# DLRM tower: first-layer weights loaded once with per-place side factors, pad clearing moved to the scalar engine, group schedule and second low split re-timed

A Trainium2 kernel in raw Bass, reviewed for correctness before it was run.

## The reference

~~~python
import numpy as np
import jax
import jax.numpy as jnp
def _softmax(x, axis=-1):
    return jax.nn.softmax(x, axis=axis)
def _gelu(x):
    return jax.nn.gelu(x, approximate=True)
def _silu(x):
    return jax.nn.silu(x)
def _sigmoid(x):
    return jax.nn.sigmoid(x)
def _layernorm(x, axis=-1, eps=1e-05):
    m = jnp.mean(x, axis=axis, keepdims=True)
    v = jnp.var(x, axis=axis, keepdims=True)
    return (x - m) / jnp.sqrt(v + eps)
def _scatter_add(tgt, idx, src, axis=0):
    return tgt.at[idx].add(src)
def _segment_sum(src, seg, n):
    return jax.ops.segment_sum(src, seg, n)
kernel_name = 'mk_dlrm_tower_d1_rec_r8_24401c'
def setup_inputs(seed: int=0):
    np.random.seed(seed)
    _w = jnp.asarray
    def _rec_inputs():
        import jax
        import jax.numpy as jnp
        _tk = jax.random.key(seed)
        dense_ctx = jax.random.normal(jax.random.fold_in(_tk, 190), (2048, 16), jnp.float32)
        ids = jnp.stack([jax.random.randint(jax.random.fold_in(_tk, 200 + f), (2048,), 0, v, jnp.int32) for f, v in enumerate([1250, 1000, 1250, 1250, 1250, 1250, 125000, 12500, 1000, 1250, 12500, 1250, 1000, 1250, 12500, 12500, 12500, 1000, 1000, 1250, 1000, 1250, 1000, 1250, 1000, 1250, 1250])], axis=1)
        tbl_0 = 0.05 * jax.random.normal(jax.random.fold_in(_tk, 500 + 0), (1250, 128), jnp.float32)
        tbl_1 = 0.05 * jax.random.normal(jax.random.fold_in(_tk, 500 + 1), (1000, 128), jnp.float32)
        tbl_2 = 0.05 * jax.random.normal(jax.random.fold_in(_tk, 500 + 2), (1250, 128), jnp.float32)
        tbl_3 = 0.05 * jax.random.normal(jax.random.fold_in(_tk, 500 + 3), (1250, 128), jnp.float32)
        tbl_4 = 0.05 * jax.random.normal(jax.random.fold_in(_tk, 500 + 4), (1250, 128), jnp.float32)
        tbl_5 = 0.05 * jax.random.normal(jax.random.fold_in(_tk, 500 + 5), (1250, 128), jnp.float32)
        tbl_6 = 0.05 * jax.random.normal(jax.random.fold_in(_tk, 500 + 6), (125000, 128), jnp.float32)
        tbl_7 = 0.05 * jax.random.normal(jax.random.fold_in(_tk, 500 + 7), (12500, 128), jnp.float32)
        tbl_8 = 0.05 * jax.random.normal(jax.random.fold_in(_tk, 500 + 8), (1000, 128), jnp.float32)
        tbl_9 = 0.05 * jax.random.normal(jax.random.fold_in(_tk, 500 + 9), (1250, 128), jnp.float32)
        tbl_10 = 0.05 * jax.random.normal(jax.random.fold_in(_tk, 500 + 10), (12500, 128), jnp.float32)
        tbl_11 = 0.05 * jax.random.normal(jax.random.fold_in(_tk, 500 + 11), (1250, 128), jnp.float32)
        tbl_12 = 0.05 * jax.random.normal(jax.random.fold_in(_tk, 500 + 12), (1000, 128), jnp.float32)
        tbl_13 = 0.05 * jax.random.normal(jax.random.fold_in(_tk, 500 + 13), (1250, 128), jnp.float32)
        tbl_14 = 0.05 * jax.random.normal(jax.random.fold_in(_tk, 500 + 14), (12500, 128), jnp.float32)
        tbl_15 = 0.05 * jax.random.normal(jax.random.fold_in(_tk, 500 + 15), (12500, 128), jnp.float32)
        tbl_16 = 0.05 * jax.random.normal(jax.random.fold_in(_tk, 500 + 16), (12500, 128), jnp.float32)
        tbl_17 = 0.05 * jax.random.normal(jax.random.fold_in(_tk, 500 + 17), (1000, 128), jnp.float32)
        tbl_18 = 0.05 * jax.random.normal(jax.random.fold_in(_tk, 500 + 18), (1000, 128), jnp.float32)
        tbl_19 = 0.05 * jax.random.normal(jax.random.fold_in(_tk, 500 + 19), (1250, 128), jnp.float32)
        tbl_20 = 0.05 * jax.random.normal(jax.random.fold_in(_tk, 500 + 20), (1000, 128), jnp.float32)
        tbl_21 = 0.05 * jax.random.normal(jax.random.fold_in(_tk, 500 + 21), (1250, 128), jnp.float32)
        tbl_22 = 0.05 * jax.random.normal(jax.random.fold_in(_tk, 500 + 22), (1000, 128), jnp.float32)
        tbl_23 = 0.05 * jax.random.normal(jax.random.fold_in(_tk, 500 + 23), (1250, 128), jnp.float32)
        tbl_24 = 0.05 * jax.random.normal(jax.random.fold_in(_tk, 500 + 24), (1000, 128), jnp.float32)
        tbl_25 = 0.05 * jax.random.normal(jax.random.fold_in(_tk, 500 + 25), (1250, 128), jnp.float32)
        tbl_26 = 0.05 * jax.random.normal(jax.random.fold_in(_tk, 500 + 26), (1250, 128), jnp.float32)
        _rk = jax.random.fold_in(_tk, 7)
        W_top1 = 0.0521996 * jax.random.normal(jax.random.fold_in(_tk, 801), (367, 512), jnp.float32)
        W_top2 = 0.0441942 * jax.random.normal(jax.random.fold_in(_tk, 802), (512, 256), jnp.float32)
        W_top3 = 0.0625 * jax.random.normal(jax.random.fold_in(_tk, 803), (256, 1), jnp.float32)
        b_top1 = jnp.zeros((512,), jnp.float32)
        b_top2 = jnp.zeros((256,), jnp.float32)
        return (dense_ctx, ids, tbl_0, tbl_1, tbl_2, tbl_3, tbl_4, tbl_5, tbl_6, tbl_7, tbl_8, tbl_9, tbl_10, tbl_11, tbl_12, tbl_13, tbl_14, tbl_15, tbl_16, tbl_17, tbl_18, tbl_19, tbl_20, tbl_21, tbl_22, tbl_23, tbl_24, tbl_25, tbl_26, W_top1, b_top1, W_top2, b_top2, W_top3)
    dense_ctx, ids, tbl_0, tbl_1, tbl_2, tbl_3, tbl_4, tbl_5, tbl_6, tbl_7, tbl_8, tbl_9, tbl_10, tbl_11, tbl_12, tbl_13, tbl_14, tbl_15, tbl_16, tbl_17, tbl_18, tbl_19, tbl_20, tbl_21, tbl_22, tbl_23, tbl_24, tbl_25, tbl_26, W_top1, b_top1, W_top2, b_top2, W_top3 = _rec_inputs()
    def _L0_rec_setup():
        import jax, jax.numpy as jnp
        import numpy as np
        NUM_FEATURES = 27
        EMBED_DIM = 128
        BATCH = 4096
        key = jax.random.key(seed)
        inputs = jax.random.normal(key, (BATCH, NUM_FEATURES, EMBED_DIM), dtype=jnp.float32)
        return {'inputs': inputs}
    _L0_rec_all = _L0_rec_setup()
    _L0_rec_in = {k: v for k, v in _L0_rec_all.items() if k in ()}
    del _L0_rec_all
    return {'dense_ctx': dense_ctx, 'ids': ids, 'tbl_0': tbl_0, 'tbl_1': tbl_1, 'tbl_2': tbl_2, 'tbl_3': tbl_3, 'tbl_4': tbl_4, 'tbl_5': tbl_5, 'tbl_6': tbl_6, 'tbl_7': tbl_7, 'tbl_8': tbl_8, 'tbl_9': tbl_9, 'tbl_10': tbl_10, 'tbl_11': tbl_11, 'tbl_12': tbl_12, 'tbl_13': tbl_13, 'tbl_14': tbl_14, 'tbl_15': tbl_15, 'tbl_16': tbl_16, 'tbl_17': tbl_17, 'tbl_18': tbl_18, 'tbl_19': tbl_19, 'tbl_20': tbl_20, 'tbl_21': tbl_21, 'tbl_22': tbl_22, 'tbl_23': tbl_23, 'tbl_24': tbl_24, 'tbl_25': tbl_25, 'tbl_26': tbl_26, 'W_top1': W_top1, 'b_top1': b_top1, 'W_top2': W_top2, 'b_top2': b_top2, 'W_top3': W_top3}
def reference(dense_ctx, ids, tbl_0, tbl_1, tbl_2, tbl_3, tbl_4, tbl_5, tbl_6, tbl_7, tbl_8, tbl_9, tbl_10, tbl_11, tbl_12, tbl_13, tbl_14, tbl_15, tbl_16, tbl_17, tbl_18, tbl_19, tbl_20, tbl_21, tbl_22, tbl_23, tbl_24, tbl_25, tbl_26, W_top1, b_top1, W_top2, b_top2, W_top3):
    import jax
    import jax.numpy as jnp
    def _L0_rec_ref(inputs):
        import jax, jax.numpy as jnp
        import numpy as np
        NUM_FEATURES = 27
        EMBED_DIM = 128
        BATCH = 4096
        interactions = jnp.einsum('bnd,bmd->bnm', inputs, inputs)
        n = inputs.shape[1]
        i, j = jnp.triu_indices(n, k=1)
        return interactions[:, i, j]
    e = jnp.stack([tbl_0[ids[:, 0]], tbl_1[ids[:, 1]], tbl_2[ids[:, 2]], tbl_3[ids[:, 3]], tbl_4[ids[:, 4]], tbl_5[ids[:, 5]], tbl_6[ids[:, 6]], tbl_7[ids[:, 7]], tbl_8[ids[:, 8]], tbl_9[ids[:, 9]], tbl_10[ids[:, 10]], tbl_11[ids[:, 11]], tbl_12[ids[:, 12]], tbl_13[ids[:, 13]], tbl_14[ids[:, 14]], tbl_15[ids[:, 15]], tbl_16[ids[:, 16]], tbl_17[ids[:, 17]], tbl_18[ids[:, 18]], tbl_19[ids[:, 19]], tbl_20[ids[:, 20]], tbl_21[ids[:, 21]], tbl_22[ids[:, 22]], tbl_23[ids[:, 23]], tbl_24[ids[:, 24]], tbl_25[ids[:, 25]], tbl_26[ids[:, 26]]], axis=1)
    z = _L0_rec_ref(e)
    z = z.reshape(z.shape[0], -1)
    h = jnp.concatenate([z, dense_ctx], axis=1)
    h = jnp.maximum(h @ W_top1 + b_top1, 0.0)
    h = jnp.maximum(h @ W_top2 + b_top2, 0.0)
    y = h @ W_top3
    return y
_drawn_inputs = setup_inputs
def setup_inputs(seed=0):
    import zlib
    import numpy as np
    out = dict(_drawn_inputs(seed))
    spreads = {'b_top1': (0.0, 0.1), 'b_top2': (0.0, 0.1)}
    factors = {}
    for name, (base, spread) in spreads.items():
        noise = np.random.default_rng([zlib.crc32(name.encode()), seed]).standard_normal(out[name].shape)
        drawn = base * np.exp(spread * noise) if base else spread * noise
        out[name] = jnp.asarray(drawn.astype(out[name].dtype))
    for name, factor in factors.items():
        out[name] = (out[name] * factor).astype(out[name].dtype)
    return out
~~~

## The kernel before

This version passed the check below.

~~~python
from contextlib import ExitStack
import numpy as np
import concourse.bass as bass
from concourse import mybir
P = 128
FEATURES = 27
DIM = 128
BATCH = 2048
CTX = 16
HID1, HID2 = 512, 256
TILES = BATCH // P
GROUP = 2
GROUPS = TILES // GROUP
WIDE = GROUP * P
QUAD = 32
QUADS = P // QUAD
SLOT = 7
UNIT_SETS = 8
UNIT = UNIT_SETS * QUADS
UNITS = WIDE // UNIT
SMALL_ROWS = 1000
CHUNKS = 8
ROWS_P = SMALL_ROWS // CHUNKS
SMALL = 8
RAW = 3
LARGE = FEATURES - SMALL
TURNS = (LARGE + 3) // 4
GROUP_TURNS = SMALL // 2 + GROUP * TURNS
PER_BANK = GROUP_TURNS // 2
CTX_AT = P - QUAD
def turn_slots(k):
    return min(4, LARGE - 4 * k)
STEPS = [("tile", 0, 0), ("layer1", 0), ("tile", 0, 1), ("small", 4), ("layer1", 1), ("tile", 0, 2),
         ("tile", 0, 3), ("small", 6), ("layer1", 2), ("tile", 0, 4), ("layer1", 3),
         ("unit", 0), ("layer2", 0), ("unit", 1), ("tile", 1, 0), ("unit", 2), ("tile", 1, 1),
         ("layer2", 1), ("tile", 1, 2), ("unit", 3), ("tile", 1, 3), ("layer3",), ("tile", 1, 4),
         ("unit", 4), ("unit", 5), ("next small", 0), ("unit", 6), ("unit", 7), ("next small", 2)]
ORDER = [("small", 0), ("small", 2)] + [step for step in STEPS if step[0] in ("small", "tile")]
TILE_UNITS = UNITS // GROUP
def small_turn(k):
    return ORDER.index(("small", k - k % 2))
def tile_turn(s, k):
    return ORDER.index(("tile", s, k))
def tower(nc, ids, ids_small, large_tables, small_tables, ctx_t, w1_upper, w1_lower, b1, w2, b2, w3, out):
    fp32, fp32r, int32 = mybir.dt.float32, mybir.dt.float32r, mybir.dt.int32
    ACT = mybir.ActivationFunctionType
    ALU = mybir.AluOpType
    with ExitStack() as stack:
        def sb(name, shape, dt=fp32):
            return stack.enter_context(nc.sbuf_tensor(name, shape, dt))
        def sem(name):
            return stack.enter_context(nc.semaphore(name))
        ids_sb = sb("ids_sb", [P, TILES * LARGE], int32)
        ids_now = sb("ids_now", [P, GROUP, LARGE], int32)
        rows = sb("rows", [P, GROUP, LARGE, DIM])
        side = sb("side", [P, BATCH])
        ids_row = sb("ids_row", [SMALL, WIDE], fp32r)
        picks = sb("picks", [SMALL, SMALL, P], fp32r)
        row_no = sb("row_no", [P, CHUNKS])
        raw = sb("raw", [P, RAW, 2, HID1])
        row_int = sb("row_int", [P, CHUNKS], int32)
        table_h = sb("table_h", [P, SMALL, CHUNKS, DIM], fp32r)
        table_l = sb("table_l", [P, SMALL, CHUNKS, DIM], fp32r)
        onehot = sb("onehot", [P, 2, CHUNKS, WIDE], fp32r)
        emb = sb("emb", [P, WIDE, QUAD])
        inter = sb("inter", [P, SLOT, WIDE])
        inter_h = sb("inter_h", [P, SLOT, WIDE], fp32r)
        inter_l = sb("inter_l", [P, SLOT, WIDE], fp32r)
        hid1 = sb("hid1", [P, HID1 // P, WIDE])
        hid2 = sb("hid2", [P, HID2 // P, WIDE])
        raw_table = emb[:, :, :].rearrange("p b f -> p (b f)").rearrange("p (n c) -> p n c", n=SMALL)
        w2_sb = sb("w2_sb", [P, HID1 // P, HID2])
        low_h = [hid1[:, i * 2:(i + 1) * 2, :].rearrange("p m b -> p (m b)") for i in range(2)]
        w1_sb = sb("w1_sb", [P, SLOT, HID1], fp32r)
        w3_sb = sb("w3_sb", [P, HID2 // P])
        b1_sb = sb("b1_sb", [P, HID1 // P])
        b2_sb = sb("b2_sb", [P, HID2 // P])
        ident = sb("ident", [P, P])
        y_sb = sb("y_sb", [P, TILES])
        ps_t = [stack.enter_context(nc.psum_tensor(f"ps_t{i}", [P, 4 * P], fp32)) for i in range(2)]
        ps_g = [stack.enter_context(nc.psum_tensor(f"ps_g{i}", [P, UNIT_SETS, P], fp32)) for i in range(2)]
        ps_h = stack.enter_context(nc.psum_tensor("ps_h", [P, 2, WIDE], fp32))
        ps_i = stack.enter_context(nc.psum_tensor("ps_i", [P, 2, WIDE], fp32))
        ids_in = sem("ids_in")
        ids_staged = sem("ids_staged")
        pool_passed = sem("pool_passed")
        ids_small_in = sem("ids_small_in")
        ctx_in = sem("ctx_in")
        weights_in = sem("weights_in")
        table_in = [sem(f"table_in_{n}") for n in range(SMALL)]
        table_high = sem("table_high")
        table_split = sem("table_split")
        w1_in = [sem(f"w1_in_{j}") for j in range(SLOT)]
        w1_high = sem("w1_high")
        w1_split = sem("w1_split")
        const_zero = sem("const_zero")
        const_made = sem("const_made")
        pads_zero = sem("pads_zero")
        picks_made = sem("picks_made")
        row_no_made = sem("row_no_made")
        low_made = sem("low_made")
        ids_row_ready = sem("ids_row_ready")
        ids_spread = sem("ids_spread")
        onehot_ready = [sem(f"onehot_ready_{i}") for i in range(2)]
        onehot_used = [sem(f"onehot_used_{i}") for i in range(2)]
        rows_in = [[sem(f"rows_in_{s}_{k}") for k in range(TURNS)] for s in range(GROUP)]
        transposed = sem("transposed")
        turn_out = [sem(f"turn_out_{i}") for i in range(2)]
        unit_done = sem("unit_done")
        unit_out_act = sem("unit_out_act")
        unit_out_dve = sem("unit_out_dve")
        inter_high = sem("inter_high")
        inter_low = sem("inter_low")
        layer1_done = sem("layer1_done")
        layer1_out = sem("layer1_out")
        layer2_done = sem("layer2_done")
        layer2_out = sem("layer2_out")
        layer3_done = sem("layer3_done")
        layer3_out = sem("layer3_out")
        out_stored = sem("out_stored")
        def copy_blocks(copy, u, which, done):
            for j in which:
                for q in range(QUADS):
                    n = min(SLOT, FEATURES - q * SLOT)
                    to = inter[QUAD * q:QUAD * (q + 1), 0:n, u * UNIT:(u + 1) * UNIT]
                    last = copy(to.rearrange("p m (c b) -> p b c m", b=QUADS)[:, j],
                                ps_g[u % 2][QUAD * j:QUAD * (j + 1), :,
                                            j * FEATURES + q * SLOT:j * FEATURES + q * SLOT + n])
            last.then_inc(done, 1)
        def hidden(c, final):
            return (ps_i if final and c % 2 else ps_h)[:, c % 2, :]
        block = stack.enter_context(nc.Block())
        @block.sync
        def _(sp):
            sp.dma_start(ids_sb[:, :], ids).then_inc(ids_in, 16)
            sp.dma_start(side[0:SMALL, :].bitcast(int32), ids_small).then_inc(ids_small_in, 16)
            for n in range(SMALL):
                sp.dma_start(raw_table[0:ROWS_P, n, :], small_tables[n].rearrange("(p c) d -> p (c d)", c=CHUNKS)
                             ).then_inc(table_in[n], 16)
            for copy in range(2):
                sp.dma_start(side[CTX_AT + copy * CTX:CTX_AT + (copy + 1) * CTX, :], ctx_t).then_inc(ctx_in, 16)
            sp.dma_start(w2_sb[:, :, :], w2).then_inc(weights_in, 16)
            sp.dma_start(b1_sb[:, :], b1).then_inc(weights_in, 16)
            sp.dma_start(b2_sb[:, :], b2).then_inc(weights_in, 16)
            sp.dma_start(w3_sb[:, :], w3).then_inc(weights_in, 16)
            for j in range(SLOT):
                if j >= RAW:
                    sp.wait_ge(w1_split, j + 1 - RAW)
                sp.dma_start(raw[:, j % RAW, 0, :], w1_upper[:, j, :]).then_inc(w1_in[j], 16)
                sp.dma_start(raw[:, j % RAW, 1, :], w1_lower[:, j, :]).then_inc(w1_in[j], 16)
            sp.wait_ge(layer3_out, GROUPS + 1)
            sp.dma_start(out, y_sb[:, :]).then_inc(out_stored, 16)
            sp.wait_ge(out_stored, 16)
        @block.gpsimd
        def _(pool):
            def gather_tile(indices, s):
                for i in range(LARGE):
                    nc.gpsimd.indirect_dma_start(
                        rows[:, s, i, :], None, large_tables[i],
                        bass.IndirectOffsetOnAxis(ap=indices[:, i:i + 1], axis=0),
                    ).then_inc(rows_in[s][i // 4], 16)
            nc.gpsimd.memset(ident[:, :], 0.0).then_inc(const_zero, 1)
            nc.gpsimd.memset(hid1[0:SMALL, :, :], 0.0).then_inc(const_zero, 1)
            pool.wait_ge(const_zero, 2)
            nc.gpsimd.affine_select(out=ident[:, :], in_=ident[:, :], compare_op=ALU.not_equal, fill=1.0,
                                    base=0, pattern=[[-1, P]], channel_multiplier=1).then_inc(const_made, 1)
            block_of = hid1[0:SMALL, :, :].rearrange("p c d -> p (c d)").rearrange("p (k d) -> p k d", k=SMALL)
            nc.gpsimd.affine_select(out=block_of, in_=block_of, compare_op=ALU.not_equal, fill=1.0,
                                    base=0, pattern=[[-1, SMALL], [0, P]], channel_multiplier=1).then_inc(const_made, 1)
            nc.gpsimd.iota(row_int[:, :], pattern=[[1, CHUNKS]], base=0,
                           channel_multiplier=CHUNKS).then_inc(const_made, 1)
            pool.wait_ge(ids_in, 16)
            for s in range(GROUP):
                gather_tile(ids_sb[:, s * LARGE:(s + 1) * LARGE], s)
            with pool.Fori(1, GROUPS) as g:
                for s in range(GROUP):
                    pool.wait_ge(transposed, (g - 1) * (GROUP * TURNS) + (s + 1) * TURNS)
                    pool.sem_inc(pool_passed, 1)
                    nc.gpsimd.tensor_copy(ids_now[:, s, :], ids_sb[:, bass.ds(g * (GROUP * LARGE) + s * LARGE, LARGE)]
                                          ).then_inc(ids_staged, 1)
                    pool.wait_ge(ids_staged, (g - 1) * GROUP + (s + 1))
                    pool.sem_inc(pool_passed, 1)
                    gather_tile(ids_now[:, s, :], s)
        @block.tensor
        def _(pe):
            def spread_ids(k, g):
                for i in range(2):
                    last = nc.tensor.matmul(ps_i[:, i, :], picks[:, k + i, :], ids_row[:, :], start=True, stop=True)
                last.then_inc(ids_spread, 1)
            def look_up_small(k, g):
                turn = small_turn(k)
                pe.wait_ge(onehot_ready[k % 2], g * (SMALL // 2) + (k // 2 + 1))
                if k % 2 == 1 and k + 1 < SMALL:
                    spread_ids(k + 1, g)
                if k % 2 == 0:
                    pe.wait_ge(turn_out[turn % 2], g * PER_BANK + (turn // 2 + 1))
                to = ps_t[turn % 2][:, (k % 2) * WIDE:(k % 2 + 1) * WIDE]
                for c in range(CHUNKS):
                    for part in (table_h, table_l):
                        last = nc.tensor.matmul(to, part[0:ROWS_P, k, c, :], onehot[0:ROWS_P, k % 2, c, :],
                                                start=(c == 0 and part is table_h),
                                                stop=(c == CHUNKS - 1 and part is table_l))
                last.then_inc(onehot_used[k % 2], 1)
            def transpose(s, k, g):
                turn = tile_turn(s, k)
                pe.wait_ge(rows_in[s][k], (g + 1) * (16 * turn_slots(k)))
                pe.wait_ge(turn_out[turn % 2], g * PER_BANK + (turn // 2 + 1))
                for i in range(turn_slots(k)):
                    last = nc.tensor.transpose(ps_t[turn % 2][:, i * P:(i + 1) * P], rows[:, s, 4 * k + i, :],
                                               ident[:, :])
                last.then_inc(transposed, 1)
            def layer1(c, g, final=False):
                pe.wait_ge(inter_high, (g + 1) * GROUP)
                if c == 0:
                    pe.wait_ge(layer3_out, g + 1)
                elif not final:
                    pe.wait_ge(layer1_out, g * (HID1 // P) + c)
                elif c >= 2:
                    pe.wait_ge(layer1_out, g * (HID1 // P) + (c - 1))
                for part in (inter_h, inter_l):
                    if part is inter_l:
                        pe.wait_ge(inter_low, (g + 1) * GROUP)
                    for j in range(SLOT):
                        last = nc.tensor.matmul(hidden(c, final), w1_sb[:, j, c * P:(c + 1) * P], part[:, j, :],
                                                start=(j == 0 and part is inter_h),
                                                stop=(j == SLOT - 1 and part is inter_l))
                last.then_inc(layer1_done, 1)
            def layer2(c, g, final=False):
                if c == 0:
                    pe.wait_ge(layer1_out, g * (HID1 // P) + (HID1 // P - 1 if final else HID1 // P))
                elif not final:
                    pe.wait_ge(layer2_out, g * (HID2 // P) + c)
                for j in range(HID1 // P):
                    if j == HID1 // P - 1 and c == 0 and final:
                        pe.wait_ge(layer1_out, (g + 1) * (HID1 // P))
                    last = nc.tensor.matmul(hidden(c, final), w2_sb[:, j, c * P:(c + 1) * P], hid1[:, j, :],
                                            start=(j == 0), stop=(j == HID1 // P - 1))
                last.then_inc(layer2_done, 1)
            def layer3(g):
                pe.wait_ge(layer2_out, (g + 1) * (HID2 // P))
                for s in range(GROUP):
                    for j in range(HID2 // P):
                        last = nc.tensor.matmul(ps_h[:, 0, s:s + 1], hid2[:, j, s * P:(s + 1) * P], w3_sb[:, j:j + 1],
                                                start=(j == 0), stop=(j == HID2 // P - 1))
                last.then_inc(layer3_done, 1)
            def multiply(u, g):
                pe.wait_ge(unit_out_act, g * UNITS + (u + 1))
                pe.wait_ge(unit_out_dve, g * UNITS + (u + 1))
                for c in range(UNIT_SETS):
                    b = u * UNIT + c * QUADS
                    last = nc.tensor.matmul(
                        ps_g[u % 2][:, c, 0:QUADS * FEATURES].rearrange("p (b f) -> p b f", b=QUADS),
                        emb[:, b:b + QUADS, :].rearrange("p b f -> p (b f)"),
                        emb[:, b:b + QUADS, 0:FEATURES], start=True, stop=True)
                last.then_inc(unit_done, 1)
            def embeddings_whole(turns, g):
                pe.wait_ge(turn_out[0], g * PER_BANK + ((turns + 1) // 2 + 1))
                pe.wait_ge(turn_out[1], g * PER_BANK + (turns // 2 + 1))
            def look_up_pair(k, g):
                for i in (k, k + 1):
                    look_up_small(i, g)
            def group(g, first=False, final=False):
                for kind, *which in STEPS:
                    if kind == "tile":
                        transpose(*which, g)
                    elif kind == "small":
                        if first:
                            pe.wait_ge(table_split, which[0] + 2)
                        look_up_pair(*which, g)
                        if not final and which[0] == SMALL - 2:
                            pe.wait_ge(ids_row_ready, g + 2)
                            spread_ids(0, g + 1)
                    elif kind == "unit":
                        if which[0] == 0:
                            embeddings_whole(tile_turn(1, 0), g)
                        if which[0] == TILE_UNITS:
                            embeddings_whole(GROUP_TURNS, g)
                        multiply(*which, g)
                    elif kind == "next small" and not final:
                        look_up_pair(*which, g + 1)
                    elif kind == "layer1" and not first:
                        layer1(*which, g - 1)
                    elif kind == "layer2" and not first:
                        layer2(*which, g - 1)
                    elif kind == "layer3" and not first:
                        layer3(g - 1)
            pe.wait_ge(const_made, 3)
            pe.wait_ge(picks_made, 1)
            pe.wait_ge(ids_row_ready, 1)
            spread_ids(0, 0)
            for k in range(4):
                pe.wait_ge(table_split, k + 1)
                look_up_small(k, 0)
            pe.wait_ge(pads_zero, 1)
            group(0, first=True)
            pe.wait_ge(w1_split, SLOT)
            pe.wait_ge(weights_in, 16 * 4)
            with pe.Fori(1, GROUPS - 1) as g:
                group(g)
            group(GROUPS - 1, final=True)
            for c in range(HID1 // P):
                layer1(c, GROUPS - 1, final=True)
            for c in range(HID2 // P):
                layer2(c, GROUPS - 1, final=True)
            layer3(GROUPS - 1)
        @block.scalar
        def _(act):
            def copy_small(k, g):
                turn = small_turn(k)
                act.wait_ge(onehot_used[1], g * (SMALL // 2) + (k // 2 + 2))
                nc.scalar.copy(emb[:, :, LARGE + k:LARGE + k + 2], ps_t[turn % 2][:, :].rearrange("p (f b) -> p b f", f=2)
                               ).then_inc(turn_out[turn % 2], 1)
            def copy_tile(s, k, g):
                turn, n = tile_turn(s, k), turn_slots(k)
                act.wait_ge(transposed, g * (GROUP * TURNS) + (s * TURNS + k + 1))
                nc.scalar.copy(emb[:, s * P:(s + 1) * P, 4 * k:4 * k + n],
                               ps_t[turn % 2][:, 0:n * P].rearrange("p (f b) -> p b f", f=n)
                               ).then_inc(turn_out[turn % 2], 1)
            def layer1_act(c, g, final=False):
                act.wait_ge(layer1_done, g * (HID1 // P) + (c + 1))
                nc.scalar.activation(hid1[:, c, :], hidden(c, final), ACT.Relu, bias=b1_sb[:, c:c + 1]
                                     ).then_inc(layer1_out, 1)
            def layer2_act(c, g, final=False):
                act.wait_ge(layer2_done, g * (HID2 // P) + (c + 1))
                nc.scalar.activation(hid2[:, c, :], hidden(c, final), ACT.Relu, bias=b2_sb[:, c:c + 1]
                                     ).then_inc(layer2_out, 1)
            def layer3_act(g):
                act.wait_ge(layer3_done, g + 1)
                nc.scalar.copy(y_sb[:, bass.ds(g * GROUP, GROUP)], ps_h[:, 0, 0:GROUP]).then_inc(layer3_out, 1)
            def split_high(s, g):
                act.wait_ge(unit_out_act, g * UNITS + ((s + 1) * TILE_UNITS + 2))
                act.wait_ge(unit_out_dve, g * UNITS + ((s + 1) * TILE_UNITS + 2))
                nc.scalar.copy(inter_h[:, :, s * P:(s + 1) * P], inter[:, :, s * P:(s + 1) * P]).then_inc(inter_high, 1)
            def high_weights(j):
                act.wait_ge(w1_in[j], 32)
                nc.scalar.copy(w1_sb[:, j, :], raw[:, j % RAW, 0, :])
                if j >= 2:
                    act.wait_ge(w1_split, j - 1)
                nc.scalar.copy(low_h[j % 2].bitcast(fp32r), raw[:, j % RAW, 1, :]).then_inc(w1_high, 1)
            def group(g, first=False, final=False):
                for kind, *which in STEPS:
                    if kind == "tile":
                        copy_tile(*which, g)
                    elif kind == "small":
                        copy_small(*which, g)
                    elif kind == "unit":
                        u = which[0]
                        act.wait_ge(unit_done, g * UNITS + (u + 1))
                        if u == 0:
                            nc.scalar.copy(inter[CTX_AT:P, SLOT - 1, :], side[CTX_AT:P, bass.ds(g * WIDE, WIDE)])
                        copy_blocks(nc.scalar.copy, u, (2, 3), unit_out_act)
                        if first:
                            for j in range(2 * u, min(2 * u + 2, SLOT)):
                                high_weights(j)
                        if u == TILE_UNITS:
                            split_high(0, g)
                        if u == UNITS - 1:
                            if not final:
                                copy_small(0, g + 1)
                            split_high(1, g)
                    elif kind == "next small" and which[0] == 2 and not final:
                        copy_small(2, g + 1)
                    elif kind == "layer1" and not first:
                        layer1_act(*which, g - 1)
                    elif kind == "layer2" and not first:
                        layer2_act(*which, g - 1)
                    elif kind == "layer3" and not first:
                        layer3_act(g - 1)
            act.sem_inc(unit_out_act, 2)
            act.sem_inc(turn_out[0], 1)
            act.sem_inc(turn_out[1], 1)
            act.sem_inc(layer3_out, 1)
            for n in range(SMALL):
                act.wait_ge(table_in[n], 16)
                nc.scalar.copy(table_h[0:ROWS_P, n, :, :].rearrange("p c d -> p (c d)"), raw_table[0:ROWS_P, n, :]
                               ).then_inc(table_high, 1)
            act.wait_ge(ctx_in, 32)
            act.wait_ge(table_split, SMALL)
            for k in (0, 2):
                copy_small(k, 0)
            group(0, first=True)
            act.wait_ge(weights_in, 16 * 4)
            with act.Fori(1, GROUPS - 1) as g:
                group(g)
            group(GROUPS - 1, final=True)
            for c in range(HID1 // P):
                layer1_act(c, GROUPS - 1, final=True)
            for c in range(HID2 // P):
                layer2_act(c, GROUPS - 1, final=True)
            layer3_act(GROUPS - 1)
        @block.vector
        def _(dve):
            def cast_ids(g):
                nc.vector.tensor_copy(ids_row[:, :], side[0:SMALL, bass.ds(g * WIDE, WIDE)].bitcast(int32)
                                      ).then_inc(ids_row_ready, 1)
            def compare(k, g):
                dve.wait_ge(ids_spread, g * (SMALL // 2) + (k // 2 + 1))
                dve.wait_ge(onehot_used[k % 2], g * (SMALL // 2) + (k // 2 + 1))
                nc.vector.tensor_tensor(
                    onehot[0:ROWS_P, k % 2, :, :],
                    ps_i[0:ROWS_P, k % 2, :].unsqueeze(1).to_broadcast([ROWS_P, CHUNKS, WIDE]),
                    row_no[0:ROWS_P, :].unsqueeze(2).to_broadcast([ROWS_P, CHUNKS, WIDE]),
                    ALU.is_equal).then_inc(onehot_ready[k % 2], 1)
            def split_table(n):
                dve.wait_ge(table_high, n + 1)
                high = table_h[0:ROWS_P, n, :, :].rearrange("p c d -> p (c d)").bitcast(fp32)
                nc.vector.tensor_tensor(table_l[0:ROWS_P, n, :, :].rearrange("p c d -> p (c d)"),
                                        raw_table[0:ROWS_P, n, :], high, ALU.subtract).then_inc(table_split, 1)
            def split_weights(j):
                dve.wait_ge(w1_high, j + 1)
                low = raw[:, j % RAW, 1, :]
                nc.vector.tensor_tensor(low, low, low_h[j % 2], ALU.subtract
                                        ).then_inc(low_made, 1)
                dve.wait_ge(low_made, j + 1)
                nc.vector.tensor_tensor(w1_sb[:, j, :], w1_sb[:, j, :].bitcast(fp32), low, ALU.add
                                        ).then_inc(w1_split, 1)
            def split_low(s, g):
                dve.wait_ge(inter_high, g * GROUP + (s + 1))
                part = slice(s * P, (s + 1) * P)
                nc.vector.tensor_tensor(inter_l[:, :, part], inter[:, :, part], inter_h[:, :, part].bitcast(fp32),
                                        ALU.subtract).then_inc(inter_low, 1)
            def group(g, first=False, final=False):
                for k in range(4, SMALL):
                    compare(k, g)
                if not final:
                    cast_ids(g + 1)
                    for k in range(2):
                        compare(k, g + 1)
                for u in range(UNITS):
                    dve.wait_ge(unit_done, g * UNITS + (u + 1))
                    copy_blocks(nc.vector.tensor_copy, u, (0, 1), unit_out_dve)
                    if first:
                        for j in range(2 * u, min(2 * u + 2, SLOT)):
                            split_weights(j)
                    if u == TILE_UNITS:
                        split_low(0, g)
                    if u == TILE_UNITS + 1 and not final:
                        for k in range(2, 4):
                            compare(k, g + 1)
                split_low(1, g)
            dve.sem_inc(onehot_used[0], 1)
            dve.sem_inc(onehot_used[1], 1)
            dve.sem_inc(unit_out_dve, 2)
            dve.wait_ge(const_made, 3)
            nc.vector.tensor_copy(picks[:, :, :], hid1[0:SMALL, :, :].rearrange("p c d -> p (c d)")
                                  .rearrange("p (k d) -> p k d", k=SMALL)).then_inc(picks_made, 1)
            nc.vector.tensor_copy(row_no[:, :], row_int[:, :]).then_inc(row_no_made, 1)
            dve.wait_ge(ids_small_in, 16)
            cast_ids(0)
            dve.wait_ge(row_no_made, 1)
            for k in range(2):
                compare(k, 0)
            for n in range(SMALL):
                split_table(n)
            dve.wait_ge(table_split, SMALL)
            nc.vector.memset(emb[:, :, FEATURES:QUAD], 0.0).then_inc(pads_zero, 1)
            for k in range(2, 4):
                compare(k, 0)
            group(0, first=True)
            with dve.Fori(1, GROUPS - 1) as g:
                group(g)
            group(GROUPS - 1, final=True)
def spread_rows(w_top1, order):
    upper = np.zeros((P, SLOT, HID1), w_top1.dtype)
    lower = np.zeros((P, SLOT, HID1), w_top1.dtype)
    place = np.argsort(order)
    first, second = (place[i] for i in np.triu_indices(FEATURES, k=1))
    n, m = np.minimum(first, second), np.maximum(first, second)
    upper[QUAD * (m // SLOT) + n, m % SLOT] = w_top1[:len(first)]
    lower[QUAD * (n // SLOT) + m, n % SLOT] = w_top1[:len(first)]
    upper[CTX_AT:CTX_AT + CTX, SLOT - 1] = w_top1[len(first):]
    lower[CTX_AT + CTX:P, SLOT - 1] = w_top1[len(first):]
    return upper, lower
def kernel(**inputs):
    import concourse.bacc as bacc
    from concourse.bass_utils import run_bass_kernel_spmd
    nc = bacc.Bacc("TRN2", target_bir_lowering=False, num_devices=1)
    arrays = {}
    def dram(name, a):
        arrays[name] = a = np.ascontiguousarray(a)
        return nc.dram_tensor(name, a.shape, mybir.dt.from_np(a.dtype), kind="ExternalInput").ap()
    x = {name: np.asarray(a) for name, a in inputs.items()}
    tables = [x[f"tbl_{f}"] for f in range(FEATURES)]
    small = [f for f in range(FEATURES) if len(tables[f]) == SMALL_ROWS]
    large = [f for f in range(FEATURES) if len(tables[f]) != SMALL_ROWS]
    upper, lower = spread_rows(x["W_top1"], large + small)
    out = nc.dram_tensor("y", (BATCH, 1), mybir.dt.float32, kind="ExternalOutput").ap()
    by_tile = x["ids"].reshape(P, TILES, FEATURES)
    tower(
        nc,
        dram("ids", by_tile[:, :, large].reshape(P, TILES * LARGE)),
        dram("ids_small", by_tile[:, :, small].transpose(2, 1, 0).reshape(SMALL, BATCH)),
        [dram(f"tbl_{f}", tables[f]) for f in large],
        [dram(f"tbl_{f}", tables[f]) for f in small],
        dram("dense_ctx", x["dense_ctx"].reshape(P, TILES, CTX).transpose(2, 1, 0).reshape(CTX, BATCH)),
        dram("w1_upper", upper),
        dram("w1_lower", lower),
        dram("b1", x["b_top1"].reshape(HID1 // P, P).T),
        dram("w2", x["W_top2"].reshape(HID1 // P, P, HID2).transpose(1, 0, 2)),
        dram("b2", x["b_top2"].reshape(HID2 // P, P).T),
        dram("w3", x["W_top3"].reshape(HID2 // P, P).T),
        out.rearrange("(p t) o -> p (t o)", p=P),
    )
    results = run_bass_kernel_spmd(nc, [arrays], core_ids=[0]).results[0]
    return results["y"]
~~~

## The change

The change halves the first-layer weight traffic. One symmetric weight array is loaded, and a per-partition table of signs and masks makes each place hold either the rounded weight or its remainder, with one ScalarE and one VectorE instruction per slot. Clearing the embedding pads moves from VectorE to ScalarE. The step list is reordered so that first-layer, transpose and gram work interleave more evenly, and the second half's low split runs after the next group's first comparison so that VectorE delivers one-hots sooner.

~~~diff
--- before.py
+++ after.py
@@ -21,28 +21,28 @@
 SMALL_ROWS = 1000
 CHUNKS = 8
 ROWS_P = SMALL_ROWS // CHUNKS
 SMALL = 8
-RAW = 3
+RAW = 4
 LARGE = FEATURES - SMALL
 TURNS = (LARGE + 3) // 4
 GROUP_TURNS = SMALL // 2 + GROUP * TURNS
 PER_BANK = GROUP_TURNS // 2
 CTX_AT = P - QUAD
 def turn_slots(k):
     return min(4, LARGE - 4 * k)
-STEPS = [("tile", 0, 0), ("layer1", 0), ("tile", 0, 1), ("small", 4), ("layer1", 1), ("tile", 0, 2),
-         ("tile", 0, 3), ("small", 6), ("layer1", 2), ("tile", 0, 4), ("layer1", 3),
-         ("unit", 0), ("layer2", 0), ("unit", 1), ("tile", 1, 0), ("unit", 2), ("tile", 1, 1),
-         ("layer2", 1), ("tile", 1, 2), ("unit", 3), ("tile", 1, 3), ("layer3",), ("tile", 1, 4),
-         ("unit", 4), ("unit", 5), ("next small", 0), ("unit", 6), ("unit", 7), ("next small", 2)]
+STEPS = [("tile", 0, 0), ("tile", 0, 1), ("layer1", 0), ("small", 4), ("tile", 0, 2), ("layer1", 1),
+         ("tile", 0, 3), ("small", 6), ("tile", 0, 4), ("layer1", 2), ("unit", 0), ("layer1", 3),
+         ("tile", 1, 0), ("unit", 1), ("layer2", 0), ("tile", 1, 1), ("unit", 2), ("tile", 1, 2),
+         ("layer2", 1), ("tile", 1, 3), ("unit", 3), ("tile", 1, 4), ("layer3",), ("unit", 4),
+         ("unit", 5), ("next small", 0), ("unit", 6), ("unit", 7), ("next small", 2)]
 ORDER = [("small", 0), ("small", 2)] + [step for step in STEPS if step[0] in ("small", "tile")]
 TILE_UNITS = UNITS // GROUP
 def small_turn(k):
     return ORDER.index(("small", k - k % 2))
 def tile_turn(s, k):
     return ORDER.index(("tile", s, k))
-def tower(nc, ids, ids_small, large_tables, small_tables, ctx_t, w1_upper, w1_lower, b1, w2, b2, w3, out):
+def tower(nc, ids, ids_small, large_tables, small_tables, ctx_t, w1, w1_sides, b1, w2, b2, w3, out):
     fp32, fp32r, int32 = mybir.dt.float32, mybir.dt.float32r, mybir.dt.int32
     ACT = mybir.ActivationFunctionType
     ALU = mybir.AluOpType
     with ExitStack() as stack:
@@ -56,9 +56,10 @@
         side = sb("side", [P, BATCH])
         ids_row = sb("ids_row", [SMALL, WIDE], fp32r)
         picks = sb("picks", [SMALL, SMALL, P], fp32r)
         row_no = sb("row_no", [P, CHUNKS])
-        raw = sb("raw", [P, RAW, 2, HID1])
+        raw = sb("raw", [P, RAW, HID1])
+        sides = sb("sides", [P, 2, SLOT])
         row_int = sb("row_int", [P, CHUNKS], int32)
         table_h = sb("table_h", [P, SMALL, CHUNKS, DIM], fp32r)
         table_l = sb("table_l", [P, SMALL, CHUNKS, DIM], fp32r)
         onehot = sb("onehot", [P, 2, CHUNKS, WIDE], fp32r)
@@ -69,14 +70,14 @@
         hid1 = sb("hid1", [P, HID1 // P, WIDE])
         hid2 = sb("hid2", [P, HID2 // P, WIDE])
         raw_table = emb[:, :, :].rearrange("p b f -> p (b f)").rearrange("p (n c) -> p n c", n=SMALL)
         w2_sb = sb("w2_sb", [P, HID1 // P, HID2])
-        low_h = [hid1[:, i * 2:(i + 1) * 2, :].rearrange("p m b -> p (m b)") for i in range(2)]
         w1_sb = sb("w1_sb", [P, SLOT, HID1], fp32r)
         w3_sb = sb("w3_sb", [P, HID2 // P])
         b1_sb = sb("b1_sb", [P, HID1 // P])
         b2_sb = sb("b2_sb", [P, HID2 // P])
         ident = sb("ident", [P, P])
+        zero = sb("zero", [P, 1])
         y_sb = sb("y_sb", [P, TILES])
         ps_t = [stack.enter_context(nc.psum_tensor(f"ps_t{i}", [P, 4 * P], fp32)) for i in range(2)]
         ps_g = [stack.enter_context(nc.psum_tensor(f"ps_g{i}", [P, UNIT_SETS, P], fp32)) for i in range(2)]
         ps_h = stack.enter_context(nc.psum_tensor("ps_h", [P, 2, WIDE], fp32))
@@ -84,9 +85,9 @@
         ids_in = sem("ids_in")
         ids_staged = sem("ids_staged")
         pool_passed = sem("pool_passed")
         ids_small_in = sem("ids_small_in")
-        ctx_in = sem("ctx_in")
+        ctx_sides_in = sem("ctx_sides_in")
         weights_in = sem("weights_in")
         table_in = [sem(f"table_in_{n}") for n in range(SMALL)]
         table_high = sem("table_high")
         table_split = sem("table_split")
@@ -97,9 +98,8 @@
         const_made = sem("const_made")
         pads_zero = sem("pads_zero")
         picks_made = sem("picks_made")
         row_no_made = sem("row_no_made")
-        low_made = sem("low_made")
         ids_row_ready = sem("ids_row_ready")
         ids_spread = sem("ids_spread")
         onehot_ready = [sem(f"onehot_ready_{i}") for i in range(2)]
         onehot_used = [sem(f"onehot_used_{i}") for i in range(2)]
@@ -136,19 +136,19 @@
             sp.dma_start(side[0:SMALL, :].bitcast(int32), ids_small).then_inc(ids_small_in, 16)
             for n in range(SMALL):
                 sp.dma_start(raw_table[0:ROWS_P, n, :], small_tables[n].rearrange("(p c) d -> p (c d)", c=CHUNKS)
                              ).then_inc(table_in[n], 16)
+            sp.dma_start(sides[:, :, :], w1_sides).then_inc(ctx_sides_in, 16)
             for copy in range(2):
-                sp.dma_start(side[CTX_AT + copy * CTX:CTX_AT + (copy + 1) * CTX, :], ctx_t).then_inc(ctx_in, 16)
+                sp.dma_start(side[CTX_AT + copy * CTX:CTX_AT + (copy + 1) * CTX, :], ctx_t).then_inc(ctx_sides_in, 16)
             sp.dma_start(w2_sb[:, :, :], w2).then_inc(weights_in, 16)
             sp.dma_start(b1_sb[:, :], b1).then_inc(weights_in, 16)
             sp.dma_start(b2_sb[:, :], b2).then_inc(weights_in, 16)
             sp.dma_start(w3_sb[:, :], w3).then_inc(weights_in, 16)
             for j in range(SLOT):
                 if j >= RAW:
                     sp.wait_ge(w1_split, j + 1 - RAW)
-                sp.dma_start(raw[:, j % RAW, 0, :], w1_upper[:, j, :]).then_inc(w1_in[j], 16)
-                sp.dma_start(raw[:, j % RAW, 1, :], w1_lower[:, j, :]).then_inc(w1_in[j], 16)
+                sp.dma_start(raw[:, j % RAW, :], w1[:, j, :]).then_inc(w1_in[j], 16)
             sp.wait_ge(layer3_out, GROUPS + 1)
             sp.dma_start(out, y_sb[:, :]).then_inc(out_stored, 16)
             sp.wait_ge(out_stored, 16)
         @block.gpsimd
@@ -159,10 +159,11 @@
                         rows[:, s, i, :], None, large_tables[i],
                         bass.IndirectOffsetOnAxis(ap=indices[:, i:i + 1], axis=0),
                     ).then_inc(rows_in[s][i // 4], 16)
             nc.gpsimd.memset(ident[:, :], 0.0).then_inc(const_zero, 1)
+            nc.gpsimd.memset(zero[:, :], 0.0).then_inc(const_zero, 1)
             nc.gpsimd.memset(hid1[0:SMALL, :, :], 0.0).then_inc(const_zero, 1)
-            pool.wait_ge(const_zero, 2)
+            pool.wait_ge(const_zero, 3)
             nc.gpsimd.affine_select(out=ident[:, :], in_=ident[:, :], compare_op=ALU.not_equal, fill=1.0,
                                     base=0, pattern=[[-1, P]], channel_multiplier=1).then_inc(const_made, 1)
             block_of = hid1[0:SMALL, :, :].rearrange("p c d -> p (c d)").rearrange("p (k d) -> p k d", k=SMALL)
             nc.gpsimd.affine_select(out=block_of, in_=block_of, compare_op=ALU.not_equal, fill=1.0,
@@ -331,13 +332,11 @@
                 act.wait_ge(unit_out_act, g * UNITS + ((s + 1) * TILE_UNITS + 2))
                 act.wait_ge(unit_out_dve, g * UNITS + ((s + 1) * TILE_UNITS + 2))
                 nc.scalar.copy(inter_h[:, :, s * P:(s + 1) * P], inter[:, :, s * P:(s + 1) * P]).then_inc(inter_high, 1)
             def high_weights(j):
-                act.wait_ge(w1_in[j], 32)
-                nc.scalar.copy(w1_sb[:, j, :], raw[:, j % RAW, 0, :])
-                if j >= 2:
-                    act.wait_ge(w1_split, j - 1)
-                nc.scalar.copy(low_h[j % 2].bitcast(fp32r), raw[:, j % RAW, 1, :]).then_inc(w1_high, 1)
+                act.wait_ge(w1_in[j], 16)
+                nc.scalar.activation(w1_sb[:, j, :], raw[:, j % RAW, :], ACT.Copy, scale=sides[:, 0, j:j + 1]
+                                     ).then_inc(w1_high, 1)
             def group(g, first=False, final=False):
                 for kind, *which in STEPS:
                     if kind == "tile":
                         copy_tile(*which, g)
@@ -373,10 +372,13 @@
             for n in range(SMALL):
                 act.wait_ge(table_in[n], 16)
                 nc.scalar.copy(table_h[0:ROWS_P, n, :, :].rearrange("p c d -> p (c d)"), raw_table[0:ROWS_P, n, :]
                                ).then_inc(table_high, 1)
-            act.wait_ge(ctx_in, 32)
+            act.wait_ge(ctx_sides_in, 48)
             act.wait_ge(table_split, SMALL)
+            act.wait_ge(const_made, 3)
+            nc.scalar.copy(emb[:, :, FEATURES:QUAD], zero[:, :].unsqueeze(2).to_broadcast([P, WIDE, QUAD - FEATURES])
+                           ).then_inc(pads_zero, 1)
             for k in (0, 2):
                 copy_small(k, 0)
             group(0, first=True)
             act.wait_ge(weights_in, 16 * 4)
@@ -407,21 +409,21 @@
                 nc.vector.tensor_tensor(table_l[0:ROWS_P, n, :, :].rearrange("p c d -> p (c d)"),
                                         raw_table[0:ROWS_P, n, :], high, ALU.subtract).then_inc(table_split, 1)
             def split_weights(j):
                 dve.wait_ge(w1_high, j + 1)
-                low = raw[:, j % RAW, 1, :]
-                nc.vector.tensor_tensor(low, low, low_h[j % 2], ALU.subtract
-                                        ).then_inc(low_made, 1)
-                dve.wait_ge(low_made, j + 1)
-                nc.vector.tensor_tensor(w1_sb[:, j, :], w1_sb[:, j, :].bitcast(fp32), low, ALU.add
-                                        ).then_inc(w1_split, 1)
+                nc.vector.scalar_tensor_tensor(w1_sb[:, j, :], raw[:, j % RAW, :], sides[:, 1, j:j + 1],
+                                               w1_sb[:, j, :].bitcast(fp32), ALU.mult, ALU.subtract
+                                               ).then_inc(w1_split, 1)
             def split_low(s, g):
                 dve.wait_ge(inter_high, g * GROUP + (s + 1))
                 part = slice(s * P, (s + 1) * P)
                 nc.vector.tensor_tensor(inter_l[:, :, part], inter[:, :, part], inter_h[:, :, part].bitcast(fp32),
                                         ALU.subtract).then_inc(inter_low, 1)
             def group(g, first=False, final=False):
-                for k in range(4, SMALL):
+                compare(4, g)
+                if not first:
+                    split_low(1, g - 1)
+                for k in range(5, SMALL):
                     compare(k, g)
                 if not final:
                     cast_ids(g + 1)
                     for k in range(2):
@@ -436,9 +438,8 @@
                         split_low(0, g)
                     if u == TILE_UNITS + 1 and not final:
                         for k in range(2, 4):
                             compare(k, g + 1)
-                split_low(1, g)
             dve.sem_inc(onehot_used[0], 1)
             dve.sem_inc(onehot_used[1], 1)
             dve.sem_inc(unit_out_dve, 2)
             dve.wait_ge(const_made, 3)
@@ -451,27 +452,31 @@
             for k in range(2):
                 compare(k, 0)
             for n in range(SMALL):
                 split_table(n)
-            dve.wait_ge(table_split, SMALL)
-            nc.vector.memset(emb[:, :, FEATURES:QUAD], 0.0).then_inc(pads_zero, 1)
             for k in range(2, 4):
                 compare(k, 0)
             group(0, first=True)
             with dve.Fori(1, GROUPS - 1) as g:
                 group(g)
             group(GROUPS - 1, final=True)
+            split_low(1, GROUPS - 1)
 def spread_rows(w_top1, order):
-    upper = np.zeros((P, SLOT, HID1), w_top1.dtype)
-    lower = np.zeros((P, SLOT, HID1), w_top1.dtype)
+    w = np.zeros((P, SLOT, HID1), w_top1.dtype)
     place = np.argsort(order)
-    first, second = (place[i] for i in np.triu_indices(FEATURES, k=1))
-    n, m = np.minimum(first, second), np.maximum(first, second)
-    upper[QUAD * (m // SLOT) + n, m % SLOT] = w_top1[:len(first)]
-    lower[QUAD * (n // SLOT) + m, n % SLOT] = w_top1[:len(first)]
-    upper[CTX_AT:CTX_AT + CTX, SLOT - 1] = w_top1[len(first):]
-    lower[CTX_AT + CTX:P, SLOT - 1] = w_top1[len(first):]
-    return upper, lower
+    n, m = (place[i] for i in np.triu_indices(FEATURES, k=1))
+    w[QUAD * (m // SLOT) + n, m % SLOT] = w_top1[:len(n)]
+    w[QUAD * (n // SLOT) + m, n % SLOT] = w_top1[:len(n)]
+    w[CTX_AT:CTX_AT + CTX, SLOT - 1] = w_top1[len(n):]
+    w[CTX_AT + CTX:P, SLOT - 1] = w_top1[len(n):]
+    return w
+def low_places():
+    low = np.zeros((P, SLOT), np.float32)
+    for q in range(QUADS):
+        for j in range(SLOT):
+            low[QUAD * q + min(SLOT * q + j, QUAD):QUAD * (q + 1), j] = 1.0
+    low[CTX_AT:P, SLOT - 1] = np.arange(QUAD) >= CTX
+    return low
 def kernel(**inputs):
     import concourse.bacc as bacc
     from concourse.bass_utils import run_bass_kernel_spmd
     nc = bacc.Bacc("TRN2", target_bir_lowering=False, num_devices=1)
@@ -482,9 +487,9 @@
     x = {name: np.asarray(a) for name, a in inputs.items()}
     tables = [x[f"tbl_{f}"] for f in range(FEATURES)]
     small = [f for f in range(FEATURES) if len(tables[f]) == SMALL_ROWS]
     large = [f for f in range(FEATURES) if len(tables[f]) != SMALL_ROWS]
-    upper, lower = spread_rows(x["W_top1"], large + small)
+    low = low_places()
     out = nc.dram_tensor("y", (BATCH, 1), mybir.dt.float32, kind="ExternalOutput").ap()
     by_tile = x["ids"].reshape(P, TILES, FEATURES)
     tower(
         nc,
@@ -492,10 +497,10 @@
         dram("ids_small", by_tile[:, :, small].transpose(2, 1, 0).reshape(SMALL, BATCH)),
         [dram(f"tbl_{f}", tables[f]) for f in large],
         [dram(f"tbl_{f}", tables[f]) for f in small],
         dram("dense_ctx", x["dense_ctx"].reshape(P, TILES, CTX).transpose(2, 1, 0).reshape(CTX, BATCH)),
-        dram("w1_upper", upper),
-        dram("w1_lower", lower),
+        dram("w1", spread_rows(x["W_top1"], large + small)),
+        dram("w1_sides", np.stack([2 * low - 1, low], axis=1)),
         dram("b1", x["b_top1"].reshape(HID1 // P, P).T),
         dram("w2", x["W_top2"].reshape(HID1 // P, P, HID2).transpose(1, 0, 2)),
         dram("b2", x["b_top2"].reshape(HID2 // P, P).T),
         dram("w3", x["W_top3"].reshape(HID2 // P, P).T),
~~~

## The check

The check is the build for the chip, then a run in the instruction-level simulator with its race detector on. The run must end, and the outputs must be finite and agree with the reference within bounds. The ways it can end:

A. it passes
B. a data race: two accesses to the same memory (SBUF, PSUM or DRAM) that nothing orders, a PSUM bank conflict among them
C. a semaphore race: a wait that different increments can meet, or an increment or clear that is not ordered with a wait and can change what the wait sees
D. deadlock or hang: instructions wait on each other for ever, whether the build finds the cycle, the simulator stops, or the run times out
E. NaN or inf turns up in an output or on the way
F. wrong values: finite, but they differ from the reference by more than the check allows
G. a read of memory that was never written or still holds another tile's data, or an access out of bounds
H. the build refuses the kernel: no space, an operand or instruction that the hardware rules do not allow, or a check of the builder such as low-precision accumulation
I. the chip stops the program with an error

## The review, before the run

**Deferred `split_low(1, g - 1)` (highest risk).** It now runs after `compare(4, g)`.
- Deadlock: PE `layer1(0, g-1)` waits for `inter_low >= 2g`, so `compare(4, g)` must not need later PE work. It needs `ids_spread >= 4g+3` and `onehot_used[0] >= 4g+3`. The third spread is issued inside `look_up_small(3, g)`. The used count is 1 initial + 4g + lookups 0 and 2. All of these sit in group g-1's `("next small", 2)` or earlier on PE, so there is no cycle.
- `inter_high >= 2g` comes from ACT's unit 7 of group g-1, which needs nothing from `compare(4, g)`.
- Overwrite of `inter`: ACT's context copy and unit copies of group g wait for `unit_done`. PE issues `multiply(0, g)` only after `layer1(0, g-1)` has waited for both low splits. VectorE's own unit copies come later on its queue, behind the same chain.
- `inter_l` and `inter_h`: `split_high(0, g)` follows `layer1_act(3)` on ACT, and `split_low(0, g)` waits for it. No `layer1(*, g-1)` read is left open.
- Count: two increments per group, with the sixteenth from the trailing `split_low(1, GROUPS - 1)`. Final `layer1` waits for 16.

**New `STEPS`.** Filtered to small and tile steps, the order is unchanged, so `ORDER`, the bank parity and `PER_BANK = 7` hold.
- Unit 0 still precedes `("tile", 1, 0)`, so `embeddings_whole(9)` asks for 6 and 5, which is 5 and 4 turns plus the initial one.
- `layer1(3)` needs `layer1_act(2)`, which precedes unit 0 on ACT. `layer2(0)` needs `layer1_act(3)`, which precedes unit 1's copy. `layer2(1)` and `layer3` likewise find their activations earlier on ACT.
- `tile(1,2)` needs turn 9 copied and `tile(1,3)` needs turn 10. Both copies precede anything on ACT that depends on them.
- Both halves of `ps_h` share one bank; the `layer1_out`, `layer2_out` and `layer3_out` waits still serialise PE writes against ACT reads.

**Pads.** `raw_table` aliases `emb`. The ACT pad copy follows `act.wait_ge(table_split, SMALL)`, which covers the DMA writes and both engines' reads. `zero` is covered by `const_made >= 3`, since the pool waits for `const_zero >= 3` first. PE waits for `pads_zero`. VectorE no longer touches `emb` after the splits, so dropping its own wait is harmless.

**Weights.** `raw` has four slots. Slot reuse waits for `w1_split >= j-3`, which is split j-4, and that split follows ACT's read through `w1_high`. Each `w1_in[j]` gets one DMA and is awaited at 16. `ctx_sides_in` gets three DMAs and is awaited only at the full 48; VectorE inherits `sides` through `w1_high`. Group 0 has no cycle: j=4, 5 on ACT at unit 2 need splits 0 and 1, done at unit 0; j=6 at unit 3 needs split 2, done at unit 1.

**Arithmetic.** With mask 1, ScalarE gives round(w) and VectorE gives w − round(w). With mask 0, it gives −round(w), then 0 − (−round(w)) = round(w). Both match the old result.

**Places.** Row n, column f = 7q+j is low when n ≥ f, so each mirrored pair gets one high and one low. The diagonal and pad rows have zero weight. Slot 6 of quadrant 3 is overwritten: rows 96–111 high, 112–127 low, as before. Dropping min/max is safe because both mirrored places are written.

**Space and operands.** SBUF falls by about 4 KiB to roughly 199 KiB; the Trainium skill's SBUF page leaves about 208 KiB usable. PSUM stays at eight banks. VectorE's two SBUF inputs and its pointer scalar all start at partition 0. `zero` is broadcast over two unit dimensions.

**Least trusted place:** `ACT.Copy` with a pointer `scale` writing fp32r, followed by an in-place `scalar_tensor_tensor` with fp32r output. The skill's ScalarE page allows a `[128,1]` scale in general, and fp32r outputs were already used on both engines. The builder's treatment of these two forms is unproven by the earlier version.

Chances: A 86%, B 4%, C 1%, D 3%, E 0.5%, F 2%, G 0.5%, H 2.5%, I 0.5%.
Forecast: A

## The result

The version passed the check.

## Why

The version passed. The order of accesses below is read from the code; the pass agrees with it but does not test each point separately.

**The deferred low split.** On VectorE in group g, from group 1 on, the order is `compare(4, g)`, `split_low(1, g - 1)`, then `for k in range(5, SMALL):`. On PE, `layer1(0, g - 1)` stands before `("small", 4)`, and it waits for `inter_low >= 2g`. So nothing ahead of the split on VectorE may depend on PE work after that layer.

- `compare(4, g)` asks for `ids_spread >= 4g+3`. The third spread of group g is issued in `look_up_small(3, g)`, inside `("next small", 2)` of group g-1.
- It also asks for `onehot_used[0] >= 4g+3`, which is the initial one, 4g from earlier groups, and lookups 0 and 2 of group g. Both come before `layer1(0, g - 1)`.
- The room is narrow. `compare(6, g)` needs the fourth spread, which `look_up_small(5, g)` issues inside `("small", 4)`. With the split placed after `compare(6, g)`, PE would wait in `layer1` for the split, and VectorE would wait ahead of the split for a spread behind that layer. That is a deadlock (not run).
- The trailing `split_low(1, GROUPS - 1)` supplies the sixteenth increment. Without it the final `layer1` waits for 16 with only 15 made (not run).

**Reuse of `inter`, `inter_h` and `inter_l`.** ACT writes `inter` in group g only after `unit_done`. PE raises that in `multiply(0, g)`, after `layer1(0, g - 1)` has waited for both low splits. `split_high(0, g)` runs at unit 4, after `layer1_act(3, g - 1)`, so PE has finished reading the old halves. Moving `("layer1", 3)` and the layer steps after it behind `("unit", 4)` would remove that order (not run).

**The step list.** Its small and tile steps keep their sequence, so `ORDER` and `PER_BANK` still fit the waits. Each layer step keeps the activation it needs earlier in ACT's list.

**Pads.** The pad columns share memory with `raw_table`. `act.wait_ge(table_split, SMALL)` comes before the ACT copy, so the staged tables are no longer needed. `act.wait_ge(const_made, 3)` covers `zero`, since the pool passed `const_zero >= 3` first. PE waits for `pads_zero` before group 0. A copy ahead of the `table_split` wait could destroy table data (not run).

**Weights.** Each `w1_in[j]` now receives one DMA, and its wait fell from 32 to 16; keeping 32 would hang (not run). A `raw` slot is reloaded only after split j-4, which is VectorE's read and follows ACT's.

Where the mask is 1 the result is w − round(w). Where it is 0, ACT writes −round(w), and 0 − (−round(w)) gives round(w). A plain scale of 1 there would negate the high weights (not run). `low_places` marks a row low when its feature is at or above its column's feature, so each mirrored pair has one high and one low place.

**Not settled.** The pass gives no error margin and no time, so whether VectorE really delivers one-hots sooner is open. No run isolates one edit from the others.

## On a chip

A chip run would still have to show that ScalarE's scaled `ACT.Copy` and VectorE's `scalar_tensor_tensor` round their fp32r outputs as the simulator does, since the high and low weights depend on that rounding. Whether the new step order saves time is also open. This rests on the code; no chip run is shown.

## The review in hindsight

The forecast was right. The deciding step was the first one: "so `compare(4, g)` must not need later PE work". The review then counted both semaphores that the comparison waits on, and placed every increment in `("next small", 2)` of the group before, or earlier.

There the change moves the low split behind a new wait, and the numbers close it. The review did not add how little room remains: `compare(6, g)` ahead of the split would already have closed a cycle.

The place it trusted least was the builder's treatment of `ACT.Copy` with a pointer scale and of the in-place `scalar_tensor_tensor` with fp32r output. Reading the kernel could not settle that; the pass shows that both were accepted.

## What to carry to other kernels

When a step is moved behind a wait on another engine, list what that wait needs, find each increment in the other engine's order, and check that none stands behind the consumer of the moved step. When a loop's tail moves into the next trip, check that the last trip still has its own copy and that the total matches the final wait. When the number of DMAs on a semaphore changes, recount every wait on it. When two instructions replace several through masks and signs, work out each mask value and each mirrored place by hand.
